# A change to a kernel

A Trainium2 kernel in raw Bass. Each change is traced through the code before it is run; then its result is given, and at the end why.

## The inputs

From the reference program:

~~~python
kernel_name = 'mk_prb_d1_jaxref_r8_d2275f'
_drawn_inputs = setup_inputs
def setup_inputs(seed: int=0):
    np.random.seed(seed)
    _w = jnp.asarray
    def _L0_attn_setup():
        import jax, jax.numpy as jnp
        import numpy as np
        B, S, E, H = (2, 256, 128, 8)
        DH = E // H
        F = DH // 2
        key = jax.random.key(seed)
        ks = jax.random.split(key, 7)
        sc = E ** (-0.5)
        return {'x': jax.random.normal(ks[0], (B, S, E), dtype=jnp.float32), 'Wq': jax.random.normal(ks[1], (E, E), dtype=jnp.float32) * sc, 'Wk': jax.random.normal(ks[2], (E, E), dtype=jnp.float32) * sc, 'Wv': jax.random.normal(ks[3], (E, E), dtype=jnp.float32) * sc, 'norm_w': jnp.ones((H, DH), dtype=jnp.float32), 'Wo': jax.random.normal(ks[4], (E, E), dtype=jnp.float32) * sc, 'bo': jnp.zeros((E,), dtype=jnp.float32), 'diff_weight': jnp.float32(0.2)}
    _L0_attn_in = _L0_attn_setup()
    def _L0_ffn_setup():
        import jax, jax.numpy as jnp
        import numpy as np
        D_MODEL, FF_DIM = (128, 256)
        N_SHARED, N_ROUTED, TOP_K = (1, 8, 2)
        BATCH, SEQ = (2, 256)
        key = jax.random.key(seed)
        ks = jax.random.split(key, 8)
        init = lambda k, shape: jax.random.normal(k, shape, jnp.float32) * 0.02
        x = jax.random.normal(ks[0], (BATCH, SEQ, D_MODEL), jnp.float32)
        Wg = init(ks[1], (D_MODEL, N_ROUTED))
        Ws1 = init(ks[2], (D_MODEL, FF_DIM))
        Ws3 = init(ks[3], (D_MODEL, FF_DIM))
        Ws2 = init(ks[4], (FF_DIM, D_MODEL))
        We1 = init(ks[5], (N_ROUTED, D_MODEL, FF_DIM))
        We3 = init(ks[6], (N_ROUTED, D_MODEL, FF_DIM))
        We2 = init(ks[7], (N_ROUTED, FF_DIM, D_MODEL))
        return {'x': x, 'Wg': Wg, 'Ws1': Ws1, 'Ws3': Ws3, 'Ws2': Ws2, 'We1': We1, 'We3': We3, 'We2': We2}
    _L0_ffn_in = _L0_ffn_setup()
    _d = {'L0_attn_x': _L0_attn_in['x'], 'L0_attn_Wq': _L0_attn_in['Wq'], 'L0_attn_Wk': _L0_attn_in['Wk'], 'L0_attn_Wv': _L0_attn_in['Wv'], 'L0_attn_norm_w': _L0_attn_in['norm_w'], 'L0_attn_Wo': _L0_attn_in['Wo'], 'L0_attn_bo': _L0_attn_in['bo'], 'L0_attn_diff_weight': _L0_attn_in['diff_weight'], 'L0_ffn_Wg': _L0_ffn_in['Wg'], 'L0_ffn_Ws1': _L0_ffn_in['Ws1'], 'L0_ffn_Ws3': _L0_ffn_in['Ws3'], 'L0_ffn_Ws2': _L0_ffn_in['Ws2'], 'L0_ffn_We1': _L0_ffn_in['We1'], 'L0_ffn_We3': _L0_ffn_in['We3'], 'L0_ffn_We2': _L0_ffn_in['We2']}
    _x0 = _d['L0_attn_x']
    _d['L0_attn_x'] = jax.random.normal(jax.random.fold_in(jax.random.key(seed), 1), (8, 512, 128), dtype=_x0.dtype)
    del _x0
    return _d
def setup_inputs(seed=0):
    import zlib
    import numpy as np
    out = dict(_drawn_inputs(seed))
    spreads = {'L0_attn_norm_w': (1.0, 0.2), 'L0_attn_bo': (0.0, 0.1)}
    factors = {'L0_ffn_Wg': 8.0,
     'L0_ffn_Ws1': 8.0,
     'L0_ffn_Ws3': 8.0,
     'L0_ffn_Ws2': 8.0,
     'L0_ffn_We1': 8.0,
     'L0_ffn_We3': 8.0,
     'L0_ffn_We2': 8.0}
    for name, (base, spread) in spreads.items():
        noise = np.random.default_rng([zlib.crc32(name.encode()), seed]).standard_normal(out[name].shape)
        drawn = base * np.exp(spread * noise) if base else spread * noise
        out[name] = jnp.asarray(drawn.astype(out[name].dtype))
    for name, factor in factors.items():
        out[name] = (out[name] * factor).astype(out[name].dtype)
    return out
~~~

## The kernel

This version passes the check below. Parts that the changes do not touch are left out, as marked.

~~~python
import concourse.bass as bass
from concourse import mybir
from contextlib import ExitStack
def differential_attention_moe_block(
    nc: bass.Bass,
    x_in: bass.AP,
    wqkv: bass.AP,
    wo: bass.AP,
    norm_w: bass.AP,
    bo: bass.AP,
    diff_weight: bass.AP,
    wgate: bass.AP,
    wexp: bass.AP,
    out: bass.AP,
):
# ... lines 16 to 18 left out
    i32 = mybir.dt.int32
    ALU = mybir.AluOpType
    ACT = mybir.ActivationFunctionType
    AX = mybir.AxisListType.X
    BATCH, SEQ, D = x_in.shape
    P = 128
    H, DH, MAPS = 8, 16, 2
    FD = DH // MAPS
    HM = H * MAPS
    E = wgate.shape[1]
    FF = 256
    FC = FF // P
    TOPK, SHARED = 2, 1
    QT = SEQ // P
    NT = BATCH * QT
    PARTS, BAND, STEP = 2, 64, 8
    TERMS = BAND - PARTS
    COLS = HM // 2
    HC = COLS // 2
    GROUPS = HM // 4
    QUADS = GROUPS * QT
    SLOTS = BATCH * QUADS
    SCALE = float(FD) ** -0.5
    LN_EPS, RMS_EPS = 1e-5, 2.0 ** -23
    VW, NP = 32, 8
    TOK = 256
    SH_TILES = BATCH * SEQ // TOK
    RT_TILES = BATCH * SEQ * TOPK // TOK + E - 1
    TILES = SH_TILES + RT_TILES
    ROWS = RT_TILES * TOK
# ... lines 49 to 77 stand in the diff
    with ctx:
        def sb(name, shape, dt=f32):
            return ctx.enter_context(nc.sbuf_tensor(name, shape, dt))
        def pb(name):
            return ctx.enter_context(nc.psum_tensor(name, [P, SEQ], f32))
        def sem(name):
            return ctx.enter_context(nc.semaphore(name))
        ident = sb("ident", [P, P])
# ... lines 86 to 95 left out
        bo_row = sb("bo_row", [P, D])
        wg = sb("wg", [P, E])
        half = sb("half", [P, QT])
        wsh = sb("wsh", [P, 3 * FF])
# ... lines 100 to 106 stand in the diff
        ve = sb("ve", [P, NT])
        rstd = sb("rstd", [P, NT])
        nbias = sb("nbias", [P, NT])
        qparts = sb("qparts", [P, PARTS, SEQ], f32r)
        kparts = sb("kparts", [P, PARTS, SEQ], f32r)
        qop = [sb(f"qop{i}", [P, COLS, SEQ], f32r) for i in range(2)]
        kop = [sb(f"kop{i}", [P, COLS, SEQ], f32r) for i in range(2)]
        vop = [sb(f"vop{i}", [P, QT, H, VW]) for i in range(2)]
        rowmax = [sb(f"rowmax{i}", [P, 2, HC, QT]) for i in range(2)]
        mparts = [sb(f"mparts{i}", [P, QT, PARTS, 2, HC], f32r) for i in range(2)]
        mres = [sb(f"mres{i}", [P, QT, 2, HC]) for i in range(2)]
        mrows = [sb(f"mrows{i}", [PARTS * 2 * HC, SEQ]) for i in range(2)]
        probs = sb("probs", [P, NP, SEQ])
        oT = [sb(f"oT{i}", [P, SEQ]) for i in range(2)]
        o_all = [sb(f"o_all{i}", [P, QT, 4, DH + 1]) for i in range(2)]
        o_inv = [sb(f"o_inv{i}", [P, QT, 4]) for i in range(2)]
        o_sc = [sb(f"o_sc{i}", [P, QT, 4, DH]) for i in range(2)]
        o_n = [sb(f"o_n{i}", [P, QT, D]) for i in range(2)]
# ... lines 125 to 131 stand in the diff
        hid = [sb(f"hid{i}", [P, FC, TOK]) for i in range(2)]
        ysb = [sb(f"ysb{i}", [P, 2, D]) for i in range(2)]
        def scratch(at, blocks):
            return wrt_all[:, at * NT * E:(at + blocks) * NT * E].rearrange("p (i e) -> p i e", e=E)
# ... lines 136 to 138 left out
        cand = sb("cand", [P, NT, E])
        hot = sb("hot", [P, NT, E])
        rank = sb("rank", [P, E])
        tops = sb("tops", [P, 8, NT])
        wts = sb("wts", [P, TOPK, NT])
# ... lines 144 to 146 left out
        ebase = sb("ebase", [P, E])
        jrow = sb("jrow", [1, RT_TILES])
        jge = sb("jge", [1, RT_TILES, E])
# ... lines 150 to 156 stand in the diff
        O = pb("O")
# ... lines 158 to 163 stand in the diff
        s_pads, s_kone, s_ones, s_v0, s_tri = sem("op_zeroed"), sem("k_ones_set"), sem("ones_set"), sem("v_set"), sem("tri_set")
        s_pz, s_fill, s_rset = sem("zero_rows_set"), sem("xs_filled"), sem("route_consts")
        s_ln, s_rstd, s_nb, s_xn, s_bias = sem("ln_steps"), sem("rstd_ready"), sem("nbias_ready"), sem("xn_ready"), sem("bias_added")
        s_xT, s_xTc, s_z, s_eg = sem("xT_ready"), sem("xT_copied"), sem("z_ready"), sem("gate_exp")
        s_rt, s_pre, s_pc, s_sc = sem("route_steps"), sem("prefix_ready"), sem("prefix_copied"), sem("xs_scattered")
        s_q, s_k, s_v = sem("q_ready"), sem("k_ready"), sem("v_ready")
        s_q1, s_k1, s_qr, s_kr, s_vc = sem("q_hi"), sem("k_hi"), sem("q_lo"), sem("k_lo"), sem("v_copied")
        s_lay = [sem("op_half0"), sem("op_half1")]
        s_s, s_mx, s_ms, s_mT, s_mc = sem("s_ready"), sem("max_done"), sem("max_parts"), sem("mT_ready"), sem("m_copied")
        s_ml = [sem("m_rows0"), sem("m_rows1")]
        s_st, s_p, s_av, s_oe = sem("st_ready"), sem("probs_ready"), sem("av_done"), sem("O_copied")
# ... lines 175 to 207 stand in the diff
                for a in range(PARTS):
                    for h in range(2):
                        at, src = h * BAND + TERMS + a, (a * 2 + h) * HC
                        sp.dma_start(qop[par][at:at + 1, HC * hf:HC * hf + HC, :].bitcast(f32),
                                     mrows[n % 2][src:src + HC, :]).then_inc(s_ml[hf], 16)
            def load_tile(r):
                if r == 0:
# ... lines 215 to 230 stand in the diff
                else:
                    sp.wait_ge(s_pd, QT * BATCH)
                sp.dma_start(out[n].rearrange("(t p) d -> p t d", p=P), base[:, QT * n:QT * n + QT, :]).then_inc(s_out, 16)
            load_x(0)
            sp.dma_start(wqkvT[:, :, :], wqkv).then_inc(s_wqkv, 16)
            load_x(1)
            sp.dma_start(wg[:, :], wgate).then_inc(s_small, 16)
            sp.dma_start(dw_col[:, :], diff_weight.partition_broadcast(P)).then_inc(s_small, 16)
            sp.dma_start(bo_row[:, :], bo.partition_broadcast(P)).then_inc(s_small, 16)
            sp.dma_start(nw_col[:, :], norm_w.rearrange("h (e o) -> (h e) o", o=1)).then_inc(s_small, 16)
            sp.dma_start(woT[:, :], wo).then_inc(s_small, 16)
# ... lines 242 to 248 stand in the diff
            sp.wait_ge(s_ones, 1)
            sp.wait_ge(s_pads, 4)
            for i in range(2):
                for h in range(2):
                    at = h * BAND + TERMS
# ... lines 254 to 259 stand in the diff
                    if b >= 1:
                        sp.wait_ge(s_st, 4 * QUADS * b)
                    lay_half(b + 1, 1)
                if s == 9 and 1 <= b + 2 < BATCH:
                    if b >= 0:
                        sp.wait_ge(s_st, 4 * (QUADS * b + 8))
                    lay_half(b + 2, 0)
                if s == 7 and 0 <= b < BATCH:
                    lay_m(2 * b + 1)
                if s == 15 and 0 <= b + 1 < BATCH:
# ... lines 270 to 282 stand in the diff
            sp.wait_ge(s_out, 16 * BATCH)
        def over(col, width):
            return col.unsqueeze(2).to_broadcast([col.shape[0], col.shape[1], width])
        @block.gpsimd
        def _(gp):
            G = nc.gpsimd
            G.memset(half[:, :], -0.5).then_inc(s_half, 1)
            G.memset(ident[:, :], 0.0).then_inc(s_id, 1)
            G.memset(ident_b[:, :], 0.0).then_inc(s_idb, 1)
            gp.wait_ge(s_id, 1)
            G.affine_select(out=ident[:, :], in_=ident[:, :], compare_op=ALU.not_equal, fill=1.0, base=0,
                            pattern=[[-1, P]], channel_multiplier=1).then_inc(s_id, 1)
            gp.wait_ge(s_idb, 1)
            G.affine_select(out=ident_b[:, :], in_=ident_b[:, :], compare_op=ALU.not_equal, fill=1.0, base=0,
                            pattern=[[-1, P]], channel_multiplier=1).then_inc(s_idb, 1)
            gp.wait_ge(s_half, 1)
# ... lines 299 to 304 stand in the diff
                gp.wait_ge(s_xn, QT * (b + 1))
                rows = base[:, QT * b:QT * b + QT, :]
                G.tensor_tensor(rows, rows, bo_row[:, :].unsqueeze(1).to_broadcast([P, QT, D]), ALU.add).then_inc(s_bias, 1)
            def unpack(b, g):
                n = GROUPS * b + g
                gp.wait_ge(s_inv, n + 1)
                if n >= 2:
                    gp.wait_ge(s_un, 3 * (n - 1))
                odd = o_inv[n % 2][:, :, :].rearrange("p t (h i) -> p t h i", i=MAPS)[:, :, :, 1]
                G.tensor_scalar(odd, odd, ndw[:, 0:1], None, ALU.mult).then_inc(s_un, 1)
                gp.wait_ge(s_un, 3 * n + 1)
                G.tensor_tensor(o_sc[n % 2][:, :, :, :], o_all[n % 2][:, :, :, 0:DH],
                                o_inv[n % 2][:, :, :].unsqueeze(3).to_broadcast([P, QT, 4, DH]), ALU.mult).then_inc(s_un, 1)
                gp.wait_ge(s_un, 3 * n + 2)
                if g == 0 and b >= 2:
                    gp.wait_ge(s_nT, b - 1)
                    gp.wait_ge(s_ss, (QT + 1) * (b - 1))
                both = o_sc[n % 2][:, :, :, :].rearrange("p t (h i) e -> p t h i e", i=MAPS)
                G.tensor_tensor(o_n[b % 2][:, :, 2 * DH * g:2 * DH * (g + 1)].rearrange("p t (h e) -> p t h e", h=2),
                                both[:, :, :, 0, :], both[:, :, :, 1, :], ALU.add).then_inc(s_un, 1)
# ... lines 325 to 351 stand in the diff
                    gp.wait_ge(s_pc, 1)
                if 19 <= n < 24:
                    a, c, d = scan[(n - 19) % 2], scan[(n - 18) % 2], 1 << (n - 19)
                    G.tensor_tensor(c[:, NT:2 * NT, :], a[:, NT:2 * NT, :], a[:, NT - d:2 * NT - d, :], ALU.add).then_inc(s_rt, 1)
                if 26 <= n < 29:
                    a, c, d = ecnt[(n - 26) % 2], ecnt[(n - 25) % 2], 1 << (n - 26)
                    G.tensor_tensor(c[:, E:2 * E], a[:, E:2 * E], a[:, E - d:2 * E - d], ALU.add).then_inc(s_rt, 1)
# ... lines 359 to 374 left out
            gp.wait_ge(s_tri, 2)
            G.affine_select(out=tri[:, :], in_=tri[:, :], compare_op=ALU.is_ge, fill=1.0, base=0,
                            pattern=[[-1, P]], channel_multiplier=1).then_inc(s_tri, 1)
            for i in range(2):
                G.memset(vop[i][:, :, :, :], 0.0).then_inc(s_v0, 1)
            gp.wait_ge(s_v0, 2)
            for i in range(2):
# ... lines 382 to 388 stand in the diff
                   allow_small_or_imprecise_dtypes=True).then_inc(s_rset, 1)
            G.iota(jrow[:, :], pattern=[[1, RT_TILES]], base=0, channel_multiplier=0,
                   allow_small_or_imprecise_dtypes=True).then_inc(s_rset, 1)
            for i in range(2):
# ... lines 393 to 406 stand in the diff
                if s == 3 and 1 <= b:
                    rms_pow(b - 1)
                if s in (6, 10, 14) and 0 <= b < BATCH:
                    unpack(b, (s - 6) // 4)
                for n in range(R_STEPS):
                    if R_POOL.get(n) == slot:
                        route(n)
                if slot >= SCAT0:
                    for _ in range(3):
# ... lines 416 to 436 stand in the diff
                    act.wait_ge(s_lay[0], 16 * 8 * b)
                    act.wait_ge(s_lay[1], 16 * 8 * b)
                A(qparts[:, 0, :], F[1 if b == 0 else 2][:, :], ACT.Copy).then_inc(s_q1, 1)
            def copy_k(b):
                act.wait_ge(s_k, b + 1)
                if b >= 1:
                    act.wait_ge(s_lay[0], 16 * 8 * b)
                    act.wait_ge(s_lay[1], 16 * 8 * b)
                A(kparts[:, 0, :], F[2][:, :], ACT.Copy).then_inc(s_k1, 1)
            def copy_v(b):
                act.wait_ge(s_v, b + 1)
                if b == 0:
                    act.wait_ge(s_v0, 4)
                A(vop[b % 2][:, :, :, 0:DH], F[2][:, :].rearrange("p (t h e) -> p t h e", t=QT, h=H), ACT.Copy).then_inc(s_vc, 1)
            def copy_m(n):
                act.wait_ge(s_mT, n + 1)
                if n >= 2:
                    act.wait_ge(s_ml[n % 2], 64 * (n // 2))
# ... lines 455 to 461 stand in the diff
                    act.wait_ge(s_kone, 64)
                A(oT[n % 2][:, :], O[:, :], ACT.Copy).then_inc(s_oe, 1)
            def copy_o(b, g):
# ... lines 465 to 468 left out
                A(o_all[n % 2][:, :, :, :], F[2][:, :].rearrange("p (t j c) -> p t j c", t=QT, j=4)[:, :, :, 0:DH + 1],
                  ACT.Copy).then_inc(s_oc, 1)
            def copy_nT(b):
                act.wait_ge(s_nT, b + 1)
                if b >= 1:
                    act.wait_ge(s_pj, b)
                A(nT[:, :], F[2][:, :], ACT.Copy).then_inc(s_nc, 1)
# ... lines 476 to 482 stand in the diff
                if j >= 2:
# ... lines 484 to 498 stand in the diff
                A(eg[:, QT * b0:QT * b1, :].rearrange("p i e -> p (i e)"), bank[:, 0:(b1 - b0) * QT * E], ACT.Exp, scale=-1.0).then_inc(s_eg, 1)
            def copy_prefix():
                act.wait_ge(s_pre, 1)
                act.wait_ge(s_rset, 6)
                A(wrt_all[:, 7 * NT * E:9 * NT * E], F[0][:, :], ACT.Copy).then_inc(s_pc, 1)
            normalise(0)
            copy_xT(0)
# ... lines 506 to 524 stand in the diff
                for k in range(4):
                    if 0 <= slot < SLOTS:
                        exp_tile(slot, k)
                    if k == 1:
                        if s % 4 == 0 and slot >= 4 and slot <= SLOTS:
# ... lines 530 to 540 left out
                        if s == 7 and 1 <= b + 2 < BATCH:
                            copy_q(b + 2)
                        if s == 8 and 1 <= b + 2 < BATCH:
# ... lines 544 to 555 stand in the diff
        def _(dve):
            V = nc.vector
            def ln_stats(b):
                dve.wait_ge(s_x[b], 16)
                for t in range(QT):
                    V.bn_stats(out=stats[:, QT * b + t, :], in_=base[:, QT * b + t, :]).then_inc(s_ln, 1)
# ... lines 562 to 576 left out
            def route(n):
# ... lines 578 to 636 left out
                if n == 39:
                    V.reduce_sum(jexp[:, :], jge[:, :, 0:E - 1], AX).then_inc(s_rt, 1)
                if n == 40:
                    V.tensor_copy(jidx[:, :], jexp[:, :]).then_inc(s_rt, 1)
            def row_max(slot, k):
                n = 4 * slot + k
                q, hf = slot % QUADS, slot // 8 % 2
                dve.wait_ge(s_s, n + 1)
# ... lines 645 to 651 stand in the diff
                if i == 0:
                    dve.wait_ge(s_mx, 32 * (n + 1))
                    if n >= 2:
                        dve.wait_ge(s_mT, n - 1)
                    V.tensor_scalar(mparts[hf][:, :, 0, :, :], m, -1.0, None, ALU.mult).then_inc(s_ms, 1)
                if i == 1:
                    dve.wait_ge(s_ms, 3 * n + 1)
                    V.tensor_tensor(mres[hf][:, :, :, :], m, mparts[hf][:, :, 0, :, :].bitcast(f32), ALU.add).then_inc(s_ms, 1)
# ... lines 660 to 699 left out
            def add_proj(b, last):
# ... lines 701 to 703 left out
                if last:
                    dve.wait_ge(s_cmb, 8 * (b + 1))
                for t in range(QT):
                    row = base[:, QT * b + t, :]
# ... lines 708 to 714 stand in the diff
                for k in range(TOPK):
                    for t in range(QT):
                        if k:
                            dve.wait_ge(s_cmb, 8 * b + t + 1)
                        row = base[:, QT * b + t, :]
                        V.scalar_tensor_tensor(out=row, in0=gbuf[b][:, k, t, :], scalar=wts[:, k, QT * b + t:QT * b + t + 1],
                                               in1=row, op0=ALU.mult, op1=ALU.add).then_inc(s_cmb, 1)
            V.memset(kop[0][:, :, :].bitcast(f32), 0.0).then_inc(s_pads, 1)
# ... lines 723 to 783 left out
        def _(pe):
            mm, tr = nc.tensor.matmul, nc.tensor.transpose
            free = [None, None, None]
            def claim(f, s_done, value):
                if free[f] is not None:
                    pe.wait_ge(*free[f])
                free[f] = (s_done, value)
                return F[f]
            def keep_busy(n):
# ... lines 793 to 807 stand in the diff
                pe.wait_ge(s_xTc, b + 1)
                mm(bank[:, :], wqkvT[:, 0, :], xT[:, b, :], start=True, stop=True).then_inc(s_q, 1)
            def do_k(b):
                bank = claim(2, s_kr, b + 1)
                mm(bank[:, :], wqkvT[:, 1, :], xT[:, b, :], start=True, stop=True).then_inc(s_k, 1)
            def do_v(b):
                bank = claim(2, s_vc, b + 1)
                for t in range(QT):
# ... lines 816 to 822 stand in the diff
                    last = mm(bank[:, at:at + E], xT[:, b, t * P:(t + 1) * P], wg[:, :], start=True, stop=True)
                last.then_inc(s_z, 1)
            def do_prefix():
                bank = claim(0, s_pc, 1)
# ... lines 827 to 829 left out
                mm(bank[:, 0:NT * E], ones_w[:, :], h, start=True, stop=True)
                mm(bank[:, NT * E:2 * NT * E], tri[:, :], h, start=True, stop=True).then_inc(s_pre, 1)
            def do_mT(n):
                bank = claim(2, s_mc, n + 1)
                pe.wait_ge(s_ms, 3 * n + 3)
                for t in range(QT):
                    last = tr(bank[0:PARTS * 2 * HC, t * P:(t + 1) * P],
                              mparts[n % 2][:, t, :, :, :].rearrange("p a i c -> p (a i c)").bitcast(f32), ident[:, :])
                last.then_inc(s_mT, 1)
            def do_oT(b, g):
                n = GROUPS * b + g
                bank = claim(2, s_oc, n + 1)
                pe.wait_ge(s_oe, n + 1)
                for t in range(QT):
                    last = tr(bank[:, t * P:(t + 1) * P], oT[n % 2][:, t * P:(t + 1) * P], ident[:, :])
                last.then_inc(s_ot, 1)
            def do_nT(b):
                bank = claim(2, s_nc, b + 1)
                pe.wait_ge(s_un, 3 * GROUPS * (b + 1))
                for t in range(QT):
                    last = tr(bank[:, t * P:(t + 1) * P], o_n[b % 2][:, t, :], ident[:, :])
                last.then_inc(s_nT, 1)
            def do_proj(b):
                bank = claim(2, s_pd, QT * (b + 1))
# ... lines 854 to 856 left out
                for t in range(QT):
                    last = mm(bank[:, t * P:(t + 1) * P], nT[:, t * P:(t + 1) * P], woT[:, :], start=True, stop=True)
                last.then_inc(s_pj, 1)
            def score_max(slot, k):
                n = 4 * slot + k
# ... lines 862 to 871 stand in the diff
                b, q, hf = slot // QUADS, slot % QUADS, slot // 8 % 2
                if slot % 8 == 0 and k == 0:
                    pe.wait_ge(s_ml[hf], 64 * (b + 1))
                    if b == 0:
                        pe.wait_ge(s_kone, 64)
                if n >= RING4 + 4:
                    pe.wait_ge(s_p, n - 3)
                elif n >= RING4 + 2:
# ... lines 880 to 885 stand in the diff
            def weigh(slot):
                b, g, t = slot // QUADS, slot % QUADS // QT, slot % QT
                if slot == 0:
                    pe.wait_ge(s_eg, 1)
                if t == 0 and g == 0:
                    pe.wait_ge(s_vc, b + 1)
                if t == 0 and slot:
                    pe.wait_ge(s_oe, slot // QT)
# ... lines 894 to 901 stand in the diff
            def tokens(j):
                r, i = routed(j), shared(j)
                if r is None:
                    return xT[:, i // 2, i % 2 * TOK:i % 2 * TOK + TOK]
# ... lines 906 to 914 stand in the diff
                if side == 0:
                    if j == 0:
                        pe.wait_ge(s_wsh, 16)
                    r = routed(j)
                    if r is None:
                        pe.wait_ge(s_xTc, shared(j) // 2 + 1)
                    else:
                        pe.wait_ge(s_wl[r % NW], 16 * (r // NW + 1))
                        pe.wait_ge(s_xtc, r + 1)
                for c in range(FC):
                    at = side * FF + c * P
                    last = mm(bank[:, c * TOK:(c + 1) * TOK], weights(j)[:, at:at + P], tokens(j), start=True, stop=True)
                last.then_inc((s_h1, s_h3)[side], 1)
            def down(j):
                r = routed(j)
                if r is None:
                    bank = claim(2, s_ysh, shared(j) + 1)
                else:
                    bank = claim(2, s_yc, r + 1)
                pe.wait_ge(s_hid, j + 1)
                for i in range(2):
                    for c in range(FC):
                        last = mm(bank[:, i * P:(i + 1) * P], hid[j % 2][:, c, i * P:(i + 1) * P],
# ... lines 938 to 969 left out
            do_z(1)
            for slot in range(-LEAD, SLOTS + POST):
                for k in range(4):
                    if 0 <= slot < SLOTS:
                        score_exp(slot, k)
                    if slot + LEAD < SLOTS:
                        score_max(slot + LEAD, k)
                    if k == 1:
# ... lines 978 to 998 stand in the diff
                            up(j, 1)
def kernel(**inputs):
# ... lines 1001 to 1029 left out
~~~

## The check

Each version is built for the chip and then run in the instruction-level simulator with its race detector on. The run must end, and the outputs must be finite and agree with the reference within bounds. A version can fail by a data race, a semaphore race, a deadlock, NaN or inf, wrong values, a read of memory that it has not written, or a refusal by the build. The simulator fills memory that was never written with NaN and refuses most reads of bytes that still belong to an earlier tile. The race detector takes semaphore waits and drains, with what follows from them, as order. Queue order serves between TensorE's matmuls and transposes, except in the row-tile case below; on another engine it does not order a compute instruction's write after an earlier compute instruction's read, whatever the distance. It also counts as data races, when nothing orders them, two engines on one PSUM bank and 32-partition quadrant, reads included; two matmuls from different row tiles of one tiling mode into one bank and quadrant; and two Pool instructions in which different Q7 cores both read or both write the same 16 partitions, the cores being counted from each operand's start partition. A wait on an engine's compute instruction covers its earlier compute instructions. Most reads of SBUF or PSUM bytes last written under another tensor's name are refused, padding included.

## Change 1, to the kernel above

~~~diff
--- before.py
+++ after.py
@@ -49,29 +49,29 @@
     CMAX = BATCH * SEQ // TOK
     NW = 3
     POST = 6
-    LEAD = 12
-    SH_EARLY = 13
-    SH_AT = [1, 4, 8, 11, 14, 17, 20, 23, 26, 29, 32, 35, 38, 114, 117, 120]
-    RT_AT = [42 + 3 * r // 2 for r in range(RT_TILES)]
-    TILE_AT = SH_AT[:SH_EARLY] + RT_AT + SH_AT[SH_EARLY:]
-    GATHER0 = RT_AT[-1] + 3
-    COMBINE_AT = [GATHER0 + 6 + 3 * b for b in range(BATCH - 1)]
+    LEAD = 11
+    SH_AT = [10 + 2 * i for i in range(SH_TILES)]
+    RT_AT = [43 + 71 * r // (RT_TILES - 1) for r in range(RT_TILES)]
+    TILE_AT = SH_AT + RT_AT
+    LOAD_Y0 = RT_AT[-1] + 4
+    COMBINE_AT = [LOAD_Y0 + 2 + b for b in range(BATCH - 1)]
     LN_AT = [None, None, 0, 1, 3, 4, 6, 7]
-    PREFIX_AT = 13
-    SCAT0 = 17
+    PREFIX_AT = 14
+    SCAT0 = 18
     FILL0, FILLS, FILL_ROWS = 2, 13, 6
-    RING4 = 4 * (SLOTS - LEAD + 1)
+    RING4 = 4 * (SLOTS - LEAD)
+    W = D + 1
+    NX = 4
     q_places, k_places = ((0, 4), (1, 5)), ((0, 1), (4, 5))
-    xs = nc.dram_tensor("xs", (ROWS, D), f32, kind="Internal").ap()
-    ys = nc.dram_tensor("ys", (ROWS, D), f32, kind="Internal").ap()
+    TOKENS = BATCH * SEQ
+    xs = nc.dram_tensor("xs", (ROWS, W), f32, kind="Internal").ap()
+    yt = nc.dram_tensor("yt", (TOPK * TOKENS + P, D), f32, kind="Internal").ap()
     def tile_at(slot):
         return TILE_AT.index(slot) if slot in TILE_AT else None
     def routed(j):
-        return j - SH_EARLY if j is not None and SH_EARLY <= j < SH_EARLY + RT_TILES else None
+        return j - SH_TILES if j is not None and j >= SH_TILES else None
     def shared(j):
-        if j is None or routed(j) is not None:
-            return None
-        return j if j < SH_EARLY else j - RT_TILES
+        return j if j is not None and j < SH_TILES else None
     def norm_at(slot):
         return LN_AT.index(slot) if slot in LN_AT else None
     ctx = ExitStack()
@@ -100,7 +100,7 @@
         wrt_all = sb("wrt_all", [P, NW * 3 * FF])
         wrt = [wrt_all[:, i * 3 * FF:(i + 1) * 3 * FF] for i in range(NW)]
         base = sb("base", [P, NT, D])
-        xn = sb("xn", [P, NT, D])
+        xn = sb("xn", [P, NT, W])
         xT = sb("xT", [P, BATCH, SEQ])
         stats = sb("stats", [P, NT, 6])
         mv = sb("mv", [P, NT, 2])
@@ -125,7 +125,7 @@
         sq = sb("sq", [P, D])
         o_ss = sb("o_ss", [P, 3, QT])
         nT = sb("nT", [P, SEQ])
-        xst = [sb(f"xst{i}", [P, 2, D]) for i in range(2)]
+        xst = [sb(f"xst{i}", [P, 2, W]) for i in range(NX)]
         xsT = [sb(f"xsT{i}", [P, TOK]) for i in range(2)]
         tb = [sb(f"tb{i}", [P, FC, TOK]) for i in range(2)]
         ub = [sb(f"ub{i}", [P, FC, TOK]) for i in range(2)]
@@ -150,7 +150,7 @@
         jexp = sb("jexp", [1, RT_TILES])
         jidx = sb("jidx", [1, RT_TILES], i32)
         slot_i = sb("slot_i", [P, TOPK, NT], i32)
-        gbuf = [(xn[:, :, :] if b < BATCH // 2 else xT[:, :, :].rearrange("p b (t d) -> p (b t) d", d=D))
+        gbuf = [(xn[:, :, 0:D] if b < BATCH // 2 else xT[:, :, :].rearrange("p b (t d) -> p (b t) d", d=D))
                 [:, b % 4 * 8:b % 4 * 8 + 8, :].rearrange("p (k t) d -> p k t d", k=TOPK) for b in range(BATCH)]
         S = [pb(f"S{i}") for i in range(2)]
         ST = [pb(f"ST{i}") for i in range(2)]
@@ -158,6 +158,8 @@
         F = [pb(f"F{i}") for i in range(3)]
         def st_bank(n):
             return ST[n % 2] if n < RING4 or n % 4 < 2 else S[n % 2]
+        def s_bank(n):
+            return S[n % 2] if n >= 4 * LEAD or n % 4 < 2 else ST[n % 2]
         s_x = [sem(f"x_loaded{b}") for b in range(BATCH)]
         s_wqkv, s_small, s_wsh = sem("wqkv_loaded"), sem("small_loaded"), sem("wsh_loaded")
         s_id, s_idb, s_const, s_half, s_wo = sem("ident_set"), sem("ident_b_set"), sem("const_steps"), sem("half_set"), sem("wo_scaled")
@@ -175,33 +177,42 @@
         s_ot, s_oc, s_inv, s_un = sem("oT_ready"), sem("o_all_ready"), sem("o_inv_ready"), sem("unpack_steps")
         s_ss, s_rms, s_nT, s_nc, s_pj, s_pd = sem("ss_steps"), sem("rms_ready"), sem("nT_ready"), sem("nT_copied"), sem("proj_ready"), sem("proj_added")
         s_wl = [sem(f"w_loaded{i}") for i in range(NW)]
-        s_xl = [sem(f"xs_loaded{i}") for i in range(2)]
+        s_xl = [sem(f"xs_loaded{i}") for i in range(NX)]
         s_xt, s_xtc = sem("xsT_ready"), sem("xsT_copied")
         s_h1, s_h3, s_th, s_u, s_hid = sem("h1_ready"), sem("h3_ready"), sem("tanh_ready"), sem("u_ready"), sem("hid_ready")
         s_y, s_ysh, s_yc = sem("y_ready"), sem("shared_added"), sem("y_copied")
-        s_yst = [sem(f"y_stored{i}") for i in range(2)]
+        s_ids, s_ys = sem("row_ids_set"), sem("y_scattered")
         s_g = [sem(f"gathered{b}") for b in range(BATCH)]
         s_cmb, s_out = sem("combine_steps"), sem("out_stored")
         block = ctx.enter_context(nc.Block())
         LN_A = 9
         R_HOT, R_IDX, R_STEPS = 14, 38, 41
-        R_DVE = {n: 36 + n if n < 14 else 50 + n - 14 for n in range(19)} | {
-            24: 58, 25: 59, 34: 64, 35: 65, 36: 66, 37: 67, 38: 68, 39: 69, 40: 70}
-        R_POOL = {n: 13 if n < 24 else 14 for n in (19, 20, 21, 22, 23, 26, 27, 28, 29, 30, 31, 32, 33)}
+        R_DVE = {n: 40 + n if n < 14 else 54 + n - 14 for n in range(19)} | {
+            24: 62, 25: 63, 34: 68, 35: 69, 36: 70, 37: 71, 38: 72, 39: 73, 40: 74}
+        R_POOL = {n: 14 if n < 24 else 15 for n in (19, 20, 21, 22, 23, 26, 27, 28, 29, 30, 31, 32, 33)}
+        def lay_part(engine, par, hf, src, parts, op, a, places):
+            for r in places[a]:
+                engine.dma_start(op[par][r::STEP, HC * hf:HC * hf + HC, :].bitcast(f32),
+                                 parts[src, a, :].bitcast(f32)).then_inc(s_lay[hf], 16)
         @block.sync
         def _(sp):
             def load_x(b):
                 sp.dma_start(base[:, QT * b:QT * b + QT, :], x_in[b].rearrange("(t p) d -> p t d", p=P)).then_inc(s_x[b], 16)
+            def lay_q(b, hf):
+                src = slice(64 * hf, 64 * hf + 64)
+                sp.wait_ge(s_q1, b + 1)
+                lay_part(sp, b % 2, hf, src, qparts, qop, 0, q_places)
+                sp.wait_ge(s_qr, b + 1)
+                lay_part(sp, b % 2, hf, src, qparts, qop, 1, q_places)
+            def lay_k(b, hf):
+                src = slice(64 * hf, 64 * hf + 64)
+                sp.wait_ge(s_k1, b + 1)
+                lay_part(sp, b % 2, hf, src, kparts, kop, 0, k_places)
+                sp.wait_ge(s_kr, b + 1)
+                lay_part(sp, b % 2, hf, src, kparts, kop, 1, k_places)
             def lay_half(b, hf):
-                par, src, dst = b % 2, slice(64 * hf, 64 * hf + 64), slice(HC * hf, HC * hf + HC)
-                for parts, op, s_hi, s_lo, places in ((qparts, qop, s_q1, s_qr, q_places), (kparts, kop, s_k1, s_kr, k_places)):
-                    for a in range(PARTS):
-                        if a == 0:
-                            sp.wait_ge(s_hi, b + 1)
-                        else:
-                            sp.wait_ge(s_lo, b + 1)
-                        for r in places[a]:
-                            sp.dma_start(op[par][r::STEP, dst, :].bitcast(f32), parts[src, a, :].bitcast(f32)).then_inc(s_lay[hf], 16)
+                lay_q(b, hf)
+                lay_k(b, hf)
             def lay_m(n):
                 par, hf = n // 2 % 2, n % 2
                 sp.wait_ge(s_mc, n + 1)
@@ -215,16 +226,23 @@
                     sp.wait_ge(s_rt, R_STEPS)
                 e = sp.value_load(jidx[0:1, r:r + 1], min_val=0, max_val=E - 1)
                 if r >= NW:
-                    sp.wait_ge(s_y, SH_EARLY + r - NW + 1)
+                    sp.wait_ge(s_y, SH_TILES + r - NW + 1)
                 sp.dma_start(wrt[r % NW][:, :], wexp[bass.ds(e, 1), :, :].rearrange("e p f -> (e p) f")).then_inc(s_wl[r % NW], 16)
                 if r == 0:
                     sp.wait_ge(s_sc, 16 * TOPK * NT)
-                if r >= 2:
-                    sp.wait_ge(s_xt, r - 1)
-                sp.dma_start(xst[r % 2][:, :, :], xs[TOK * r:TOK * r + TOK, :].rearrange("(p s) d -> p s d", s=2)).then_inc(s_xl[r % 2], 16)
-            def store_y(r):
-                sp.wait_ge(s_yc, r + 1)
-                sp.dma_start(ys[TOK * r:TOK * r + TOK, :].rearrange("(p s) d -> p s d", s=2), ysb[r % 2][:, :, :]).then_inc(s_yst[r % 2], 16)
+                if r >= NX:
+                    sp.wait_ge(s_ys, 16 * 2 * (r - NX + 1))
+                sp.dma_start(xst[r % NX][:, :, :], xs[TOK * r:TOK * r + TOK, :].rearrange("(p s) d -> p s d", s=2)).then_inc(s_xl[r % NX], 16)
+            def load_y(b):
+                if b == 0:
+                    sp.wait_ge(s_ys, 16 * 2 * RT_TILES)
+                    sp.wait_ge(s_xT, BATCH)
+                if b == BATCH // 2:
+                    sp.wait_ge(s_v, BATCH)
+                    sp.wait_ge(s_h3, TILES)
+                for k in range(TOPK):
+                    at = TOKENS * k + SEQ * b
+                    sp.dma_start(gbuf[b][:, k, :, :], yt[at:at + SEQ, :].rearrange("(t p) d -> p t d", p=P)).then_inc(s_g[b], 16)
             def store_out(n):
                 if n < BATCH - 1:
                     sp.wait_ge(s_cmb, 8 * (n + 1))
@@ -242,7 +260,7 @@
             sp.dma_start(wsh[:, :], wexp[E]).then_inc(s_wsh, 16)
             load_x(2)
             sp.wait_ge(s_pads, 2)
-            lay_half(0, 0)
+            lay_q(0, 0)
             lay_half(0, 1)
             for b in range(3, BATCH):
                 load_x(b)
@@ -254,6 +272,7 @@
                     sp.dma_start(kop[i][at:at + PARTS, :, :].bitcast(f32),
                                  oT[0][0:PARTS, :].unsqueeze(1).to_broadcast([PARTS, COLS, SEQ])).then_inc(s_kone, 16)
             sp.wait_ge(s_pz, 1)
+            sp.wait_ge(s_ids, 1)
             for slot in range(-LEAD, SLOTS + POST):
                 b, s = slot // QUADS, slot % QUADS
                 if s == 0 and 1 <= b + 1 < BATCH:
@@ -270,13 +289,12 @@
                     lay_m(2 * (b + 1))
                 if FILL0 <= slot < FILL0 + FILLS:
                     sp.dma_start(xs.rearrange("(p n r) d -> n p r d", p=P, n=FILLS)[slot - FILL0],
-                                 xst[0][:, 0:1, :].to_broadcast([P, FILL_ROWS, D])).then_inc(s_fill, 16)
+                                 xst[0][:, 0:1, :].to_broadcast([P, FILL_ROWS, W])).then_inc(s_fill, 16)
                 r = routed(tile_at(slot + 3))
                 if r is not None:
                     load_tile(r)
-                r = routed(tile_at(slot - 2))
-                if r is not None:
-                    store_y(r)
+                if LOAD_Y0 <= slot < LOAD_Y0 + BATCH:
+                    load_y(slot - LOAD_Y0)
                 if slot - 1 in COMBINE_AT:
                     store_out(COMBINE_AT.index(slot - 1))
             store_out(BATCH - 1)
@@ -299,6 +317,10 @@
             def ln_pow(b):
                 gp.wait_ge(s_ln, LN_A * (b + 1))
                 G.tensor_tensor(rstd[:, QT * b:QT * b + QT], ve[:, QT * b:QT * b + QT], half[:, :], ALU.pow).then_inc(s_rstd, 1)
+            def normalise(b):
+                gp.wait_ge(s_nb, b + 1)
+                for i in range(QT * b, QT * b + QT):
+                    G.tensor_scalar(xn[:, i, 0:D], base[:, i, :], rstd[:, i:i + 1], nbias[:, i:i + 1], ALU.mult, ALU.add).then_inc(s_xn, 1)
             def add_bias(b):
                 if b == 0:
                     gp.wait_ge(s_const, 4)
@@ -325,27 +347,27 @@
             def rms_pow(b):
                 gp.wait_ge(s_ss, (QT + 1) * (b + 1))
                 G.tensor_tensor(o_ss[:, 2, :], o_ss[:, 1, :], half[:, :], ALU.pow).then_inc(s_rms, 1)
+            def row_ids(k):
+                if k:
+                    gp.wait_ge(s_sc, 16 * NT * k)
+                G.iota(xn[:, :, D:W].bitcast(i32), pattern=[[P, NT], [0, 1]], base=TOKENS * k, channel_multiplier=1).then_inc(s_ids, 1)
             def scatter(n):
-                i, k = n // TOPK, n % TOPK
+                k, i = n // NT, n % NT
                 if n == 0:
                     gp.wait_ge(s_fill, 16 * FILLS)
                     gp.wait_ge(s_rt, R_IDX)
                     gp.wait_ge(s_xn, NT)
+                if i == 0:
+                    row_ids(k)
+                    gp.wait_ge(s_ids, k + 2)
                 G.indirect_dma_start(xs[:, :], bass.IndirectOffsetOnAxis(ap=slot_i[:, k, i:i + 1], axis=0),
                                      xn[:, i, :], None).then_inc(s_sc, 16)
-            def gather(n):
-                b, t, k = n // (QT * TOPK), n // TOPK % QT, n % TOPK
-                if n == 0:
-                    for i in range(2):
-                        gp.wait_ge(s_yst[i], 16 * ((RT_TILES + 1 - i) // 2))
-                    gp.wait_ge(s_sc, 16 * TOPK * NT)
-                    gp.wait_ge(s_xT, BATCH)
-                if b == BATCH // 2 and t == 0 and k == 0:
-                    gp.wait_ge(s_v, BATCH)
-                if b == BATCH - 1 and t == 0 and k == 0:
-                    gp.wait_ge(s_h3, TILES)
-                G.indirect_dma_start(gbuf[b][:, k, t, :], None, ys[:, :],
-                                     bass.IndirectOffsetOnAxis(ap=slot_i[:, k, QT * b + t:QT * b + t + 1], axis=0)).then_inc(s_g[b], 16)
+            def scatter_y(r):
+                gp.wait_ge(s_yc, r + 1)
+                gp.wait_ge(s_xl[r % NX], 16 * (r // NX + 1))
+                for i in range(2):
+                    G.indirect_dma_start(yt[:, :], bass.IndirectOffsetOnAxis(ap=xst[r % NX][:, i, D:W].bitcast(i32), axis=0),
+                                         ysb[r % 2][:, i, :], None).then_inc(s_ys, 16)
             def route(n):
                 gp.wait_ge(s_rt, n)
                 if n == 19:
@@ -382,7 +404,8 @@
                 G.memset(vop[i][:, :, :, DH:DH + 1], 1.0).then_inc(s_v0, 1)
             G.memset(qop[1][:, :, :].bitcast(f32), 0.0).then_inc(s_pads, 1)
             G.memset(kop[1][:, :, :].bitcast(f32), 0.0).then_inc(s_pads, 1)
-            G.memset(xst[0][:, :, :], 0.0).then_inc(s_pz, 1)
+            G.memset(xst[0][:, 0, 0:D], 0.0).then_inc(s_pz, 1)
+            G.iota(xst[0][:, 0, D:W].bitcast(i32), pattern=[[0, 1]], base=TOPK * TOKENS, channel_multiplier=1).then_inc(s_ids, 1)
             add_bias(0)
             add_bias(1)
             G.iota(step256[:, :], pattern=[[TOK, CMAX]], base=0, channel_multiplier=0,
@@ -393,14 +416,13 @@
                 G.memset(scan[i][:, 0:NT, :], 0.0).then_inc(s_rset, 1)
                 G.memset(ecnt[i][:, 0:E], 0.0).then_inc(s_rset, 1)
             gp.wait_ge(s_rset, 6)
-            scat, gath = 0, 0
+            scat = 0
             for slot in range(-LEAD, SLOTS + POST):
                 b, s = slot // QUADS, slot % QUADS
                 x = norm_at(slot)
                 if x is not None:
                     ln_pow(x)
-                x = norm_at(slot - 1)
-                if x is not None:
+                    normalise(x)
                     add_bias(x)
                 if s == 2 and 1 <= b:
                     unpack(b - 1, 3)
@@ -416,21 +438,19 @@
                         if scat < TOPK * NT:
                             scatter(scat)
                             scat += 1
-                if slot >= GATHER0:
-                    for _ in range(3):
-                        if gath < TOPK * NT:
-                            gather(gath)
-                            gath += 1
+                r = routed(tile_at(slot - 3))
+                if r is not None:
+                    scatter_y(r)
         @block.scalar
         def _(act):
             A = nc.scalar.activation
             def normalise(b):
                 act.wait_ge(s_nb, b + 1)
                 for i in range(QT * b, QT * b + QT):
-                    A(xn[:, i, :], base[:, i, :], ACT.Identity, bias=nbias[:, i:i + 1], scale=rstd[:, i:i + 1]).then_inc(s_xn, 1)
+                    A(xn[:, i, 0:D], base[:, i, :], ACT.Identity, bias=nbias[:, i:i + 1], scale=rstd[:, i:i + 1]).then_inc(s_xn, 1)
             def copy_xT(b):
                 act.wait_ge(s_xT, b + 1)
-                A(xT[:, b, :], (F[0] if b == 0 else ST[1] if b == 1 else F[2])[:, :], ACT.Copy).then_inc(s_xTc, 1)
+                A(xT[:, b, :], (ST[1] if b == 1 else F[0])[:, :], ACT.Copy).then_inc(s_xTc, 1)
             def copy_q(b):
                 act.wait_ge(s_q, b + 1)
                 if b >= 1:
@@ -455,7 +475,7 @@
                 A(mrows[n % 2][:, :], F[2][0:PARTS * 2 * HC, :], ACT.Copy).then_inc(s_mc, 1)
             def copy_O(b, g):
                 n = GROUPS * b + g
-                act.wait_ge(s_av, 4 * QT * (n + 1))
+                act.wait_ge(s_av, QT * (n + 1))
                 if n >= 2:
                     act.wait_ge(s_ot, n - 1)
                 if n == 0:
@@ -476,7 +496,7 @@
             def copy_xsT(r):
                 act.wait_ge(s_xt, r + 1)
                 if r >= 2:
-                    act.wait_ge(s_h3, SH_EARLY + r - 1)
+                    act.wait_ge(s_h3, SH_TILES + r - 1)
                 A(xsT[r % 2][:, :], F[0][:, 0:TOK], ACT.Copy).then_inc(s_xtc, 1)
             def tanh_half(j):
                 act.wait_ge(s_h1, j + 1)
@@ -484,15 +504,15 @@
                     act.wait_ge(s_u, j - 1)
                 A(tb[j % 2][:, :, :].rearrange("p c t -> p (c t)"), F[0][:, :], ACT.Tanh, scale=0.5).then_inc(s_th, 1)
             def copy_y(r):
-                act.wait_ge(s_y, SH_EARLY + r + 1)
+                act.wait_ge(s_y, SH_TILES + r + 1)
                 if r >= 2:
-                    act.wait_ge(s_yst[r % 2], 16 * (r // 2))
+                    act.wait_ge(s_ys, 16 * 2 * (r - 1))
                 A(ysb[r % 2][:, :, :].rearrange("p s d -> p (s d)"), F[2][:, 0:TOK], ACT.Copy).then_inc(s_yc, 1)
             def exp_tile(slot, k):
                 n = 4 * slot + k
                 act.wait_ge(s_st, n + 1)
                 if n >= NP:
-                    act.wait_ge(s_av, n - NP + 1)
+                    act.wait_ge(s_av, slot - 1)
                 A(probs[:, n % NP, :], st_bank(n)[:, :], ACT.Exp, scale=SCALE).then_inc(s_p, 1)
             def gate_exp(b0, b1, bank):
                 act.wait_ge(s_z, b1)
@@ -506,19 +526,18 @@
             normalise(1)
             copy_q(0)
             copy_k(0)
+            act.wait_ge(s_pads, 2)
+            act.wait_ge(s_k1, 1)
+            lay_part(act, 0, 0, slice(0, 64), kparts, kop, 0, k_places)
             copy_xT(1)
+            act.wait_ge(s_kr, 1)
+            lay_part(act, 0, 0, slice(0, 64), kparts, kop, 1, k_places)
             gate_exp(0, 2, O)
             for slot in range(-LEAD, SLOTS + POST):
                 b, s = slot // QUADS, slot % QUADS
-                x = norm_at(slot - 1)
-                if x is not None:
-                    copy_xT(x)
                 r = routed(tile_at(slot - 2))
                 if r is not None:
                     copy_y(r)
-                r = routed(tile_at(slot))
-                if r is not None:
-                    copy_xsT(r)
                 j = tile_at(slot - 1)
                 if j is not None:
                     tanh_half(j)
@@ -544,12 +563,15 @@
                             copy_k(b + 2)
                         if s == 10 and 0 <= b + 1 < BATCH:
                             copy_v(b + 1)
-                        x = norm_at(slot)
+                        x = norm_at(slot - 2)
                         if x is not None:
-                            normalise(x)
+                            gate_exp(x, x + 1, F[1])
                         x = norm_at(slot - 1)
                         if x is not None:
-                            gate_exp(x, x + 1, F[0])
+                            copy_xT(x)
+                        r = routed(tile_at(slot))
+                        if r is not None:
+                            copy_xsT(r)
                         if slot == PREFIX_AT:
                             copy_prefix()
         @block.vector
@@ -645,7 +667,7 @@
                 if slot % 8 == 0 and k == 0 and slot >= 16:
                     dve.wait_ge(s_ms, 3 * (slot // 8 - 1))
                 V.reduce_max(rowmax[hf][:, 1 - k % 2, q // 2 % HC, (2 * q + k // 2) % QT:(2 * q + k // 2) % QT + 1],
-                             S[n % 2][:, :], AX).then_inc(s_mx, 1)
+                             s_bank(n)[:, :], AX).then_inc(s_mx, 1)
             def max_parts(n, i):
                 hf = n % 2
                 m = rowmax[hf][:, :, :, :].rearrange("p i c t -> p t i c")
@@ -708,7 +730,7 @@
                     V.scalar_tensor_tensor(out=row, in0=F[2][:, t * P:(t + 1) * P], scalar=o_ss[:, 2, t:t + 1], in1=row,
                                            op0=ALU.mult, op1=ALU.add).then_inc(s_pd, 1)
             def combine(b, last):
-                dve.wait_ge(s_g[b], 16 * QT * TOPK)
+                dve.wait_ge(s_g[b], 16 * TOPK)
                 dve.wait_ge(s_ysh, 2 * (b + 1))
                 if not last:
                     dve.wait_ge(s_pd, QT * (b + 1))
@@ -793,15 +815,10 @@
                 for _ in range(n):
                     mm(O[:, 0:P], ident_b[:, :], ident_b[:, :], start=True, stop=True)
             def do_xT(b):
-                if b == 0:
-                    bank = claim(0, s_xTc, 1)
-                elif b == 1:
-                    bank = ST[1]
-                else:
-                    bank = claim(2, s_xTc, b + 1)
+                bank = ST[1] if b == 1 else claim(0, s_xTc, b + 1)
                 pe.wait_ge(s_xn, QT * (b + 1))
                 for t in range(QT):
-                    last = tr(bank[:, t * P:(t + 1) * P], xn[:, QT * b + t, :], ident[:, :])
+                    last = tr(bank[:, t * P:(t + 1) * P], xn[:, QT * b + t, 0:D], ident[:, :])
                 last.then_inc(s_xT, 1)
             def do_q(b):
                 bank = claim(1 if b == 0 else 2, s_qr, b + 1)
@@ -816,7 +833,7 @@
                     last = mm(bank[:, t * P:(t + 1) * P], xT[:, b, t * P:(t + 1) * P], wqkvT[:, 2, :], start=True, stop=True)
                 last.then_inc(s_v, 1)
             def do_z(b):
-                bank = O if b < 2 else claim(0, s_eg, b)
+                bank = O if b < 2 else claim(1, s_eg, b)
                 pe.wait_ge(s_xTc, b + 1)
                 for t in range(QT):
                     at = (QT * (b if b < 2 else 0) + t) * E
@@ -862,10 +879,12 @@
                 b, q, hf = slot // QUADS, slot % QUADS, slot // 8 % 2
                 if slot % 8 == 0 and k == 0:
                     pe.wait_ge(s_lay[hf], 16 * 8 * (b + 1))
-                if n >= 2:
+                if n >= 4 * LEAD + 2:
                     pe.wait_ge(s_mx, n - 1)
+                elif n >= 4:
+                    pe.wait_ge(s_mx, n - 3)
                 c, t, at = q // 2, (2 * q + k // 2) % QT, (1 - k % 2) * BAND
-                mm(S[n % 2][:, :], qop[b % 2][at:at + TERMS, c, t * P:(t + 1) * P], kop[b % 2][at:at + TERMS, c, :],
+                mm(s_bank(n)[:, :], qop[b % 2][at:at + TERMS, c, t * P:(t + 1) * P], kop[b % 2][at:at + TERMS, c, :],
                    start=True, stop=True, tile_position=(at, 0)).then_inc(s_s, 1)
             def score_exp(slot, k):
                 n = 4 * slot + k
@@ -880,6 +899,8 @@
                     pe.wait_ge(s_mx, 4 * SLOTS)
                 elif n >= 2:
                     pe.wait_ge(s_p, n - 1)
+                else:
+                    pe.wait_ge(s_mx, 4 * LEAD - 1 + n)
                 c, t, at = 2 * (q // 4) + k // 2, q % 4, k % 2 * BAND
                 mm(st_bank(n)[:, :], kop[b % 2][at:at + BAND, c, t * P:(t + 1) * P], qop[b % 2][at:at + BAND, c, :],
                    start=True, stop=True, tile_position=(at, 0)).then_inc(s_st, 1)
@@ -894,8 +915,9 @@
                 for j in range(4):
                     n = 4 * slot + j
                     pe.wait_ge(s_p, n + 1)
-                    mm(O[VW * j:VW * (j + 1), :], vop[b % 2][:, t, (4 * g + j) // MAPS, :], probs[:, n % NP, :],
-                       start=(t == 0), stop=(t == QT - 1), tile_position=(0, VW * j)).then_inc(s_av, 1)
+                    last = mm(O[VW * j:VW * (j + 1), :], vop[b % 2][:, t, (4 * g + j) // MAPS, :], probs[:, n % NP, :],
+                              start=(t == 0), stop=(t == QT - 1), tile_position=(0, VW * j))
+                last.then_inc(s_av, 1)
             def weights(j):
                 r = routed(j)
                 return wsh if r is None else wrt[r % NW]
@@ -906,9 +928,9 @@
                 return xsT[r % 2][:, :]
             def do_xsT(r):
                 bank = claim(0, s_xtc, r + 1)
-                pe.wait_ge(s_xl[r % 2], 16 * (r // 2 + 1))
+                pe.wait_ge(s_xl[r % NX], 16 * (r // NX + 1))
                 for i in range(2):
-                    last = tr(bank[:, i * P:(i + 1) * P], xst[r % 2][:, i, :], ident[:, :])
+                    last = tr(bank[:, i * P:(i + 1) * P], xst[r % NX][:, i, 0:D], ident[:, :])
                 last.then_inc(s_xt, 1)
             def up(j, side):
                 bank = claim(side, (s_u, s_hid)[side], j + 1)
@@ -978,21 +1000,21 @@
                         if 1 <= slot <= SLOTS:
                             weigh(slot - 1)
                         other(slot)
+                        x = norm_at(slot - 2)
+                        if x is not None:
+                            do_z(x)
                         x = norm_at(slot - 1)
                         if x is not None:
-                            do_z(x)
+                            do_xT(x)
                         if slot == PREFIX_AT:
                             do_prefix()
+                        r = routed(tile_at(slot))
+                        if r is not None:
+                            do_xsT(r)
                     if k == 3:
                         j = tile_at(slot - 1)
                         if j is not None:
                             down(j)
-                        x = norm_at(slot)
-                        if x is not None:
-                            do_xT(x)
-                        r = routed(tile_at(slot + 1))
-                        if r is not None:
-                            do_xsT(r)
                         j = tile_at(slot)
                         if j is not None:
                             up(j, 0)
~~~

### Trace

1. Hunks in order.
- Constants: `LEAD` 12→11, new `SH_AT`/`RT_AT`, `LOAD_Y0`, `RING4`, `W = D + 1`, `NX = 4`. `xs` widens to W; `ys` becomes `yt` with 8192+128 rows.
- `xn` and `xst` widen to W, `xst` goes from 2 to 4 buffers, `gbuf` takes `xn[:, :, 0:D]`.
- `s_bank` puts early maxima scores on `ST`.
- Semaphores: `s_xl` has 4, `s_yst[2]` is replaced by one `s_ys`, and `s_ids` is new.
- SP: lay functions are split, `load_tile` waits change, `store_y` becomes `load_y`.
- Pool: `normalise`, `row_ids`, `scatter` order, `scatter_y`; `gather` is removed.
- ACT: four k lays for batch 0 half 0; the order of `copy_xT`, `gate_exp` and `copy_xsT`; `copy_y` waits on `s_ys`; `s_av` counts per slot.
- DVE: `s_bank`, and `s_g` needs 32.
- PE: `do_xT` on F[0], `do_z` on F[1], score waits, one `s_av` increment per `weigh`, `do_xsT` moved.

2. Sizes. TOKENS = 4096 and RT_TILES = 8192/256 + 7 = 39. ROWS = 9984 = 128·13·6, so the fill view divides exactly. RT_AT runs 43, 44, 46, 48, 50, ..., 114. SH_AT runs 10..40. LOAD_Y0 = 118, the last load is at 125, and the loop ends at slot 133. Every load, scatter and combine is reached.

3. Does the id column hold written data? Pool writes `xst[0][:, 0, D:W]` with 8192+p and then increments `s_ids`. SP waits `s_pz` and `s_ids` 1 before the fills. `row_ids(k)` writes 4096k + 128i + p into all of `xn[:, :, D:W]`, and `scatter` waits `s_ids, k + 2`. For k=1 the iota first waits `s_sc, 512`. Exactly 32 scatters have been issued then, so 512 is the full total. Closed. `load_y` reads row 4096k + 512b + 128t + p, the same layout.

4. Score banks. For n < 44 the four banks are S0, S1, ST0, ST1. n=4 waits `s_mx` 1 and n=43 waits 40, so the reader four back is done. n=44 returns to S0 after 40 and waits 41; n=45 waits 42; n=46 waits 45. Closed.
`score_exp` n=0 waits `s_mx` 43 and n=1 waits 44, which cover maxima 42 and 43 on ST. ST1 at n=3 follows `do_xT(1)`, whose copy is covered by `do_z(1)` waiting `s_xTc` 2 before the loop. Tail: RING4 = 468; n=470 waits `s_mx` 512; n=472 waits `s_p` 469, which covers 468 on ST0. Closed.

5. `s_av`. Slot 2, n=8, reuses probs 0 and waits `s_av` 1, the increment of `weigh(0)`. The Trainium skill's TensorE page says matmuls complete in program order, so the last increment covers all four. `copy_O(n)` needs 4(n+1) slots. Closed.

6. F banks. `do_z(x)` claims F[1] with `s_eg` value b. `gate_exp(0,2)` gives 1 and x=2 gives 2, matching. `copy_xT` runs at LN slot + 1, `do_z` at + 2. At slot 14, `do_prefix` and its copy come at k=1, before `up` at k=3. `do_xsT` and `copy_xsT` are both in the k=1 part of their slot, before `up`. No cycle appears among printed waits.

7. `s_lay[0]` now gets increments from SP and ACT. Batch 0 half 0 totals 4·16 + 4·16 = 128. Can batch 1 increments meet the same wait? `copy_q(1)` on ACT waits both `s_lay` at 128 before it raises `s_q1` to 2, and `lay_q(1, ·)` needs that. Closed.
`s_xn` similarly: ACT gives 8, and `add_bias(1)` on Pool waits 8 before Pool's own `normalise(2)`. Closed.

8. `xst` reuse. `scatter_y(r)` has two indirect DMAs, each `.then_inc(s_ys, 16)`, on the one semaphore. It waits only `s_yc, r + 1` and `s_xl[r % NX]`. No wait on `s_ys` stands in it, so nothing makes tile r's scatters follow completion of tile r-1's.

9. Who waits for intermediate values? `copy_y(r)` waits `s_ys, 16 * 2 * (r - 1)` before overwriting `ysb[r % 2]`. For r=2 the value is 32, meant as both scatters of tile 0. ACT runs `copy_y(1)` before `copy_y(2)`, and `copy_y(1)` raises `s_yc` to 2, which releases `scatter_y(1)` on Pool (slot 47; `copy_y(2)` is at slot 48). Four DMAs can therefore be in flight on `s_ys` when ACT waits for 32. Sixteen from one tile 0 scatter plus increments of tile 1's scatters reach 32 while the other tile 0 scatter still reads `ysb[0]`.

10. Does queue order on Pool rescue this? The Trainium skill's page on DMA says SWDGE has 16 engines post +1 each, that they finish independently, and that two DMAs in flight sharing a semaphore let a wait pass early. Both scatters come from one queue, which the page says gives no completion order. So the suspicion stays.
The middle trip is alike: `copy_y(20)` waits 608 for tiles 0..18 while tile 19 may be in flight. The last, `copy_y(38)`, waits 1184 with tile 37 outstanding.

11. `load_tile(r)` for r=4 waits `s_ys` 32 at slot 47. Pool may already have issued `scatter_y(1)`, which does not depend on load 4. Increments of tile 1 can meet this wait too, while tile 0's ids in `xst[0]` are still in use. The removed `s_yst[i]` had one store per parity, and the next of that parity needed `copy_y` to have waited for it. That property went with it. The final wait of 16·2·39 = 1248 is a full total and is sound.

12. Dump rows. An unused `xs` row R carries id 8192 + R // 78. There are 9984 - 8192 = 1792 such rows, so many share an id. Both scatters of a padded tile write the same `yt` row with nothing between them. The values are never read by `load_y`, whose last row is 8191, so results do not suffer. It is still an unordered write pair in DRAM; whether the detector resolves indirect addresses is not printed. It would come at the first padded tile, most likely later than tile 1, since an expert averages 1024 rows.

13. Other operands. The Pool `tensor_scalar` uses only SBUF. `gbuf` over `xn` is written by `load_y` after `s_ys` total and `s_xT` 8; SP had waited `s_sc` in full at r=0. The xT half waits `s_v` and `s_h3` at b=4. `s_g[b]` gets 2·16 = 32, matching `combine`. Closed.

14. Weighing. The arithmetic of banks, ids and counts holds. The fault met first is the intermediate waits on `s_ys`, in `load_tile(4)` and `copy_y(2)`, which increments of `scatter_y(1)` can help meet. It is a semaphore race by code structure, whatever the timing. The dump-row overlap ranks second as a data race. Forecast: the version fails with a semaphore race on `s_ys`.

Verdict before the run: it fails with a semaphore race (chance of passing: 21 in 100).

### Result

The version failed with a semaphore race.

~~~text
SemaphoreRace: SP (I-310) waits for semaphore $186 y_scattered >= 32, which can be met by Pool (I-1474) (incremented it to 16), Pool (I-1477) (incremented it to 32) and also by Pool (I-1482) (incremented it to 48), Pool (I-1485) (incremented it to 64): on hardware the wait may pass after either.
~~~

## Trying a fix

Steps 9 and 11 found it: semaphore $186 is `s_ys`, and the SP wait for 32 is `load_tile(4)`. Pool's increments to 16 and 32 are `scatter_y(0)`, to 48 and 64 `scatter_y(1)`. A semaphore per `ysb` parity cures this and the intermediate waits in `copy_y`.

~~~diff
--- before.py
+++ after.py
@@ -182,5 +182,5 @@
         s_h1, s_h3, s_th, s_u, s_hid = sem("h1_ready"), sem("h3_ready"), sem("tanh_ready"), sem("u_ready"), sem("hid_ready")
         s_y, s_ysh, s_yc = sem("y_ready"), sem("shared_added"), sem("y_copied")
-        s_ids, s_ys = sem("row_ids_set"), sem("y_scattered")
+        s_ids, s_ys = sem("row_ids_set"), [sem(f"y_scattered{i}") for i in range(2)]
         s_g = [sem(f"gathered{b}") for b in range(BATCH)]
         s_cmb, s_out = sem("combine_steps"), sem("out_stored")
@@ -232,9 +232,10 @@
                     sp.wait_ge(s_sc, 16 * TOPK * NT)
                 if r >= NX:
-                    sp.wait_ge(s_ys, 16 * 2 * (r - NX + 1))
+                    sp.wait_ge(s_ys[r % 2], 16 * 2 * ((r - NX) // 2 + 1))
                 sp.dma_start(xst[r % NX][:, :, :], xs[TOK * r:TOK * r + TOK, :].rearrange("(p s) d -> p s d", s=2)).then_inc(s_xl[r % NX], 16)
             def load_y(b):
                 if b == 0:
-                    sp.wait_ge(s_ys, 16 * 2 * RT_TILES)
+                    for i in range(2):
+                        sp.wait_ge(s_ys[i], 16 * 2 * ((RT_TILES + 1 - i) // 2))
                     sp.wait_ge(s_xT, BATCH)
                 if b == BATCH // 2:
@@ -368,5 +369,5 @@
                 for i in range(2):
                     G.indirect_dma_start(yt[:, :], bass.IndirectOffsetOnAxis(ap=xst[r % NX][:, i, D:W].bitcast(i32), axis=0),
-                                         ysb[r % 2][:, i, :], None).then_inc(s_ys, 16)
+                                         ysb[r % 2][:, i, :], None).then_inc(s_ys[r % 2], 16)
             def route(n):
                 gp.wait_ge(s_rt, n)
@@ -507,5 +508,5 @@
                 act.wait_ge(s_y, SH_TILES + r + 1)
                 if r >= 2:
-                    act.wait_ge(s_ys, 16 * 2 * (r - 1))
+                    act.wait_ge(s_ys[r % 2], 16 * 2 * (r // 2))
                 A(ysb[r % 2][:, :, :].rearrange("p s d -> p (s d)"), F[2][:, 0:TOK], ACT.Copy).then_inc(s_yc, 1)
             def exp_tile(slot, k):
~~~

`scatter_y(r)` follows `copy_y(r)` through `s_yc`, and `copy_y(r)` first waits for all earlier increments of its parity. Tile 2 therefore cannot help meet the wait of `load_tile(4)` for tile 0. The final totals are 640 and 608, for 20 and 19 tiles. The patch costs one more semaphore. The main risk is a hidden data race on the shared dump rows of `yt`, if indirect addresses are resolved. That leaves a pass likelier than not. Chance of passing: 72 in 100.

The patched version failed with a data race.

~~~text
RaceCondition: Single-core race (core 0)
WRITE(yt) without proper synchronization with prior op WRITE(yt) that updates y_scattered0 to 80, but this WRITE only waited on y_scattered0 >= 64. Both are SDMA packets (numbered per (queue, engine) ring, over the whole run, in the order their producers registered them): prior is packets on SWDGE queue 0 (qPoolDynamic) engines 7,8,9,10 (#72 on engine 0); current is packets on SWDGE queue 0 (qPoolDynamic) engines 6,7,8,9,10 (#73 on engine 0): the two DMAs spray these bytes over their engines differently (or the simulator does not know which engine moves which byte of one of them, as for a DMA  [cut]
[cut]
~~~

### A second try, on top of the first

The semaphore race is gone, and a data race that it hid now shows, the one step 14 ranked second. The message is cut. `y_scattered0` reaches 64 after tiles 0 and 2, so 80 is the first scatter of tile 4, and the unsynchronised WRITE fits its second. A filled row R of `xs` carries id 8192 + R // 78, so up to 78 padded rows name one row of `yt`, in both DMAs of a tile and possibly in neighbouring tiles. Nothing in `scatter_y` orders two scatters, and one queue does not order their writes. A repair can put each scatter after the completion of the one before. Waits in `scatter_y` do so for every pair and need no new id layout; rows repeated within one DMA hold values that `load_y` never reads.

~~~diff
--- before.py
+++ after.py
@@ -367,5 +367,9 @@
                 gp.wait_ge(s_yc, r + 1)
                 gp.wait_ge(s_xl[r % NX], 16 * (r // NX + 1))
+                if r >= 1:
+                    gp.wait_ge(s_ys[(r - 1) % 2], 16 * 2 * ((r + 1) // 2))
                 for i in range(2):
+                    if i == 1:
+                        gp.wait_ge(s_ys[r % 2], 16 * (2 * (r // 2) + 1))
                     G.indirect_dma_start(yt[:, :], bass.IndirectOffsetOnAxis(ap=xst[r % NX][:, i, D:W].bitcast(i32), axis=0),
                                          ysb[r % 2][:, i, :], None).then_inc(s_ys[r % 2], 16)
~~~

For tile 4 the first scatter waits for 64 on the odd semaphore, tiles 1 and 3, and the second for 80 on the even one, which the message asks for. The chain then orders every pair of scatters. Each wait needs only DMAs that Pool has already issued, so no cycle arises, and later increments follow the wait. The remaining risk is a check on repeated rows inside one DMA, or a further fault hidden so far. A pass is likelier than not. Chance of passing: 77 in 100.

The patched version passed the check.

The semaphore race was gone after the first try, and this run confirms that the chained waits end the reported data race; the patched version was not run on a chip. The chained waits give up all overlap between scatters, also where no rows are shared. The rows that raced are never read by `load_y`, so these waits satisfy the check and change no output; only the first try mends a fault that could have changed one. The wait between neighbouring tiles was not tested alone. The second try's "Nothing in `scatter_y` orders two scatters" is too wide: tile r already followed tile r-2 through `s_yc` and `copy_y(r)`. Ids repeated within one DMA remain, on rows that `load_y` never reads.

## Why change 1 failed

Among DMA increments on one semaphore, as on `s_ys`, one that a wait does not count is safe only when it is ordered after that wait or after the increments that the wait counts. The Trainium skill's DMA page gives the reason: a DMA's up to 16 engines finish independently. The second fault is two unordered writes of one row: within a ring a later write is not ordered after an earlier write, and across engines nothing is. Before the change, `store_y` wrote separate rows of `ys`.

A chip would be exposed: `copy_y(2)` could overwrite `ysb[0]` while a tile 0 scatter still reads it (not run).

The trace in hindsight. The cause was reached. Steps 8 to 11 decided it: no `s_ys` wait in `scatter_y`, and step 11 named the reported SP wait at slot 47. Recounted: 608, 1184 and 1248 hold, as do 39 tiles, 1792 unused rows and bank waits 41, 42, 45. Step 12 left open whether the detector resolves indirect addresses and placed the overlap later than tile 1; the second message came at tile 4, which fits resolved rows and a first padded tile there. The race in step 9 on `copy_y(2)` was not the reported wait, but the repair changes it too.

To carry over. When per-buffer DMA semaphores are merged into one counter, check for every intermediate wait that each later increment is ordered after the wait or after the increments it counts; and when padding rows share a destination, order the DMAs that write it or give them separate rows.
